# A change to a kernel

A Trainium2 kernel in raw Bass for eight cores. Each change is traced through the code before it is run; then its result is given, and at the end why.

## The inputs

The reference program's inputs, by name, type and shape, before any split over the cores:

~~~text
L0_attn_x: float32 [4, 4096, 2048]
L0_attn_Wq: float32 [2048, 2048]
L0_attn_bq: float32 [2048]
L0_attn_Wk: float32 [2048, 2048]
L0_attn_bk: float32 [2048]
L0_attn_Wv: float32 [2048, 2048]
L0_attn_bv: float32 [2048]
L0_attn_Wo: float32 [2048, 2048]
L0_attn_bo: float32 [2048]
L0_ffn_ln_w: float32 [2048]
L0_ffn_ln_b: float32 [2048]
L0_ffn_W1: float32 [8192, 2048]
L0_ffn_b1: float32 [8192]
L0_ffn_W2: float32 [2048, 8192]
L0_ffn_b2: float32 [2048]
~~~

## The kernel

This version passes the check below. Parts that the changes do not touch are left out, as marked.

~~~python
import math
import numpy as np
import concourse.bass as bass
import concourse.mybir as mybir
F32 = mybir.dt.float32
BF16 = mybir.dt.bfloat16
I32 = mybir.dt.int32
I16 = mybir.dt.int16
I8 = mybir.dt.int8
AF = mybir.ActivationFunctionType
ALU = mybir.AluOpType
AX = mybir.AxisListType
B, S, E, H, D = 4, 4096, 2048, 16, 128
F1 = 8192
T = 2048
KT = E // 128
INVSQ = 1.0 / math.sqrt(D)
EPS = 1e-5
QCLAMP = 2.0 ** -40
EXPMASK = 0x7F800000
INVBASE = 254 << 23
EXPMASK16 = 0x7F80
INVBASE16 = 254 << 7
MAGIC = 12582912.0
RSQ_SEED = 0x5F3759DF
SQ_SEED = 0x1FBD1DF5
GUARD = 1.06
UNITS = ([("V", 0, 0), ("V", 1, 0), ("K", 0, 0), ("Q", 0, 0), ("V", 2, 0), ("K", 1, 0), ("Q", 1, 0),
          ("K", 2, 0), ("Q", 2, 0), ("K", 3, 0), ("Q", 3, 0), ("V", 3, 0)]
         + [("V", 0, 1), ("K", 0, 1), ("K", 1, 1), ("V", 1, 1), ("K", 2, 1), ("K", 3, 1), ("V", 2, 1), ("V", 3, 1)])
PERIODS = [(0, 0), (0, 1), (1, 0), (1, 1), (0, 2), (1, 2), (0, 3), (1, 3)]
for _u in range(2, len(UNITS)):
    PERIODS += [(_u, b) for b in (range(4) if UNITS[_u][2] == 0 else range(4, 8))]
NP_ = len(PERIODS)
NE = 4 * NP_
USLOT = [0, 1, 2] + [k % 2 for k in range(len(UNITS) - 3)]
UUSE = [sum(1 for w in range(u) if USLOT[w] == USLOT[u]) for u in range(len(UNITS))]
ULAST = [max(p for p in range(NP_) if PERIODS[p][0] == u) for u in range(len(UNITS))]
NQ = 128
def period_of(kind, g, b):
    u = UNITS.index((kind, g, 0 if b < 4 else 1))
    return PERIODS.index((u, b))
def pe_order():
    first = [[p for p, (u, b) in enumerate(PERIODS) if u == w] for w in range(len(UNITS))]
    slots = [(first[1][b], s) for b in (0, 1) for s in (1, 3)]
    slots += [(first[u][2], s) for u in (0, 1) for s in (1, 3)]
    slots += [(first[u][b], 3) for u in (2, 3) for b in (1, 3)]
    slots += [(p, 3) for p in first[4]]
    slots += [(p, 3) for p in first[11]]
    slots += [(first[12][0], 3), (first[12][1], 2), (first[12][2], 0), (first[12][2], 3)]
    tiles = {x: 8 + k for k, x in enumerate(slots)}
    due = None
    yield ("T", 0)
    for p, (u, b) in enumerate(PERIODS):
        for s in range(4):
            if 4 * p + s + 1 < 8:
                yield ("T", 4 * p + s + 1)
            yield ("E", 4 * p + s)
            if s == 1 and due is not None:
                yield ("N", due)
                due = None
            if (p, s) in tiles:
                yield ("T", tiles[p, s])
        if UNITS[u][0] != "V":
            due = p
ORDER = list(pe_order())
QAFTER = {}
def _spread():
    slack, done = 0.0, 0
    first = 4 * ULAST[2] + 3
    for n, (what, i) in enumerate(ORDER):
        if what == "E":
            slack += 3.5 - (0.0 if UNITS[PERIODS[i // 4][0]][0] == "V" else 2.4)
            if i < first:
                slack = 0.0
        elif what == "T":
            slack -= 5.0
        elif what == "N":
            slack -= 0.7
        if slack >= 9.3:
            QAFTER[n] = 1
            done += 1
            slack -= 9.3
    return done
QA = _spread()
NC_, ND_ = 8, (8, 5, 5)
NB_ = NQ - QA - NC_ - sum(ND_)
QB = QA + NB_
assert QB % 2 == 0 and QB >= 64
CRING = [0, 1, 2, 3, 4, 5, 7]
RING = [1, 2, 3, 4, 5, 7, 0, 6]
VW = 130
XSLOT = [i % 4 if i < 16 else i % 2 for i in range(32)]
XUSE = [sum(1 for w in range(i) if XSLOT[w] == XSLOT[i]) for i in range(32)]
XPREV = [max([w for w in range(i) if XSLOT[w] == XSLOT[i]], default=None) for i in range(32)]
XLOADS = {j: [i for i in range(32) if XPREV[i] is not None and XPREV[i] - 1 == j] for j in range(-1, 32)}
LASTQ = max(u for u in range(12) if UNITS[u][0] != "V")
def b_chunk(gq):
    return (gq + 1) * NB_ // 64 > gq * NB_ // 64
F1_ORDER = [("F1", 0, 0), ("F1", 0, 1), ("F1", 1, 0), ("F2", 0), ("F1", 1, 1), ("F1", 2, 0), ("F2", 1),
            ("F1", 2, 1), ("F1", 3, 0), ("F2", 2), ("F1", 3, 1), ("F2", 3)]
HALVES = [x[1:] for x in F1_ORDER if x[0] == "F1"]
F2_PARTS = [[(16 * t + e, a) for e in range(16) for a in range(2)] for t in range(3)]
F2_PARTS.append([(48 + 8 * g + e, a) for g in range(2) for a in range(2) for e in range(8)])
F2_SEQ = [x for part in F2_PARTS for x in part]
GSLOT = {(0, 0): 0, (0, 1): 1, (1, 0): 2, (1, 1): 0, (2, 0): 1, (2, 1): 2, (3, 0): 0, (3, 1): 1}
def build():
    nc = bass.Bass("TRN2", target_bir_lowering=False)
    sems = {}
    def sem(name):
        if name not in sems:
            sems[name] = nc.alloc_semaphore(name)
        return sems[name]
    def din(name, shape, dtype=F32):
        return nc.dram_tensor(name, shape, dtype, kind="ExternalInput").ap()
    xs = din("xs", [S, E])
    xT = din("xT", [KT, 128, T])
    wv_u = din("wv_u", [4, 128, KT * 512])
    wk_u = din("wk_u", [4, 128, KT * 512])
    wq_u = din("wq_u", [4, 128, KT * 512])
# ... lines 121 to 123 left out
    bqT = din("bqT", [128, H])
    bkT = din("bkT", [128, H])
# ... lines 126 to 134 left out
    outT = nc.dram_tensor("outT", [KT, 128, T], F32, kind="ExternalOutput").ap()
    def dtmp(name, shape, dtype):
        return nc.dram_tensor(name, shape, dtype, kind="Internal").ap()
    k_t = dtmp("k_t", [H, 128, S], BF16)
    q_t = dtmp("q_t", [H, 128, T], BF16)
# ... lines 140 to 148 left out
    def const(name, shape, dtype):
        size = int(np.prod(shape[1:])) * (2 if dtype in (BF16, I16) else 4)
        t = nc.alloc_sbuf_tensor_at(name, shape, dtype, offset=top[0])
        top[0] += (size + 31) // 32 * 32
        return t
    ident = const("ident", [128, 128], BF16)
    ones = const("ones", [128, 128], BF16)
# ... lines 156 to 175 left out
    KB = 1024
    def at(name, shape, dtype, kb):
        return nc.alloc_sbuf_tensor_at(name, shape, dtype, offset=R0 + int(kb * KB))
# ... lines 179 to 183 left out
    xb = [at("xb_a", [128, E], F32, 152), at("xb_b", [128, E], F32, 160),
          at("xb_c", [128, E], F32, 144), at("xb_d", [128, E], F32, 188.125)]
    xnb = at("xnb", [128, 2, E], BF16, 168)
    stage = at("stage", [128, 2, 4, 4 * VW], BF16, 176)
    sq = at("sq", [128, 4, 512], BF16, 184.125)
    t1 = at("t1", [128, 2, 512], F32, 188.125)
    t2 = at("t2", [128, 2, 512], F32, 192.125)
    nall = at("nall", [128, 4, 48], F32, 184.125)
    cosb = at("cosb", [128, T], BF16, 196.125)
    ssb = at("ssb", [128, T], BF16, 200.125)
    av = at("av", [128, H, T], BF16, 0)
    wos = [at("wo_a", [128, KT, 512], BF16, 64), at("wo_b", [128, KT, 512], BF16, 188)]
    kts = [at("kt_a", [128, S], BF16, 152), at("kt_b", [128, S], BF16, 80)]
    qts = [at("qt_a", [128, T], BF16, 160), at("qt_b", [128, T], BF16, 88)]
# ... lines 198 to 219 left out
    psum = nc.alloc_psum_tensor("psum", [128, 8, 512], F32)
    def bk(i):
        return psum[:, i, :]
    def av_part(s):
        return psum[:, 4 + 2 * s:6 + 2 * s, 0:2 * VW].rearrange("p b (j c) -> p b j c", c=VW)
    def at_part(s):
        return psum[:, 4 + 2 * s:6 + 2 * s, 384:512].bitcast(BF16)
    def ln_slot(i):
        return i if i < 16 else 16 + i % 2
    def tp_half(n):
        return psum[:, 5 + n % 2, :].bitcast(BF16)
    def v_evict_count(e):
        a = sum(1 for x in range(e + 1) if UNITS[PERIODS[x // 4][0]][0] == "V")
        return a, e + 1 - a
    EV = [v_evict_count(e) for e in range(NE)]
    def is_v(e):
        return UNITS[PERIODS[e // 4][0]][0] == "V"
    def wait_evicted(eng, e):
        if is_v(e):
            eng.wait_ge(sem("s_vev"), EV[e][0])
        else:
            eng.wait_ge(sem("v_rope"), EV[e][1])
    def wait_stored(eng, p):
        eng.wait_ge(sem(f"st_done{p % 2}"), 16 * (p // 2 + 1))
    NORMS = [i for what, i in ORDER if what == "N"]
    NCOL = {}
# ... lines 246 to 251 left out
    def bcast_mid(a2d, n, m):
        return bass.AP(a2d.tensor, a2d.offset, [a2d.ap[0], [0, n], [1, m]])
    def bcast_in(a2d, n, m):
        return bass.AP(a2d.tensor, a2d.offset, [a2d.ap[0], [1, n], [0, m]])
    def chunk_src(c):
        src = w1h if c < 64 else w2h
        c = c % 64
        return src[c // 2, :, (c % 2) * 2048:(c % 2 + 1) * 2048]
    NQK = sum(1 for e in range(NE) if not is_v(e))
    with nc.Block() as blk:
        @blk.gpsimd
        def _(g):
            g.memset(ones[:], 1.0).then_inc(sem("g_ones"), 1)
            g.dma_start(ident[:], eye).then_inc(sem("c_id"), 16)
            def load_unit(u):
                kind, grp, _ = UNITS[u]
                src = {"V": wv_u, "K": wk_u, "Q": wq_u}[kind]
                s = USLOT[u]
                for k4 in range(4):
                    done = sem("w_first") if u == 0 and k4 < 2 else sem(f"w_ld{s}")
                    g.dma_start(wsl[s][:, 4 * k4:4 * k4 + 4, :],
                                src[grp, :, k4 * 2048:(k4 + 1) * 2048]).then_inc(done, 16)
            load_unit(0)
            for dst, src, name in ((bq_s, bqT, "c_bq"), (bk_s, bkT, "c_bk"), (bv_s, bvT, "c_bv"),
                                   (bo_s, boT, "c_bo"), (b1_s, b1T, "c_b1"), (b2_s, b2T, "c_b2")):
                g.dma_start(dst[:], src).then_inc(sem(name), 16)
            g.wait_ge(sem("s_xn"), 4)
            load_unit(1)
            g.wait_ge(sem("s_xn"), 10)
            load_unit(2)
            g.dma_start(cosb[:], cosT[:, 0:T]).then_inc(sem("c_cos"), 16)
            g.dma_start(ssb[:], ssT[:, 0:T]).then_inc(sem("c_ss"), 16)
            def rope_sum(e, nr):
                p = e // 4
                g.wait_ge(sem("v_rope"), nr + 1)
                if e % 4 == 0 and p >= 2:
                    wait_stored(g, p - 2)
                g.tensor_tensor(stage[:, p % 2, e % 4, 0:512], t1[:, nr % 2, :], t2[:, nr % 2, :],
                                ALU.add).then_inc(sem("v_st"), 1)
            after = {}
            for u in range(3, len(UNITS)):
                prev = max(w for w in range(u) if USLOT[w] == USLOT[u])
                after.setdefault(4 * ULAST[prev] + 3, []).append(u)
            nr = 0
            for e in range(NE):
                if not is_v(e):
                    rope_sum(e, nr)
                    nr += 1
                for u in after.get(e, ()):
                    g.wait_ge(sem("t_e"), e + 1)
                    load_unit(u)
                if e == 4 * ULAST[LASTQ] + 3:
                    g.dma_start(cosb[:], cosT[:, T:S]).then_inc(sem("c_cos"), 16)
                    g.dma_start(ssb[:], ssT[:, T:S]).then_inc(sem("c_ss"), 16)
                if e == 4 * ULAST[18] - 1:
                    g.wait_ge(sem("v_nm"), len(NORMS))
# ... lines 308 to 313 left out
            def load_wo(wu):
                for k4 in range(4):
                    g.dma_start(wos[wu % 2][:, 4 * k4:4 * k4 + 4, :],
                                wo_u[wu, :, k4 * 2048:(k4 + 1) * 2048]).then_inc(sem(f"wo_ld{wu % 2}"), 16)
# ... lines 318 to 321 left out
            def load_q(c):
                if c >= NQ:
                    return
                g.dma_start(qin[:, c % 2, :], chunk_src(c)).then_inc(sem(f"q_ldp{c % 2}"), 16)
            def after_q(c):
                g.wait_ge(sem("v_q"), c + 1)
                if c % 2 == 1:
                    et, gg = divmod(c // 2 - 32, 2)
                    g.dma_start(w2q[et, :, gg * 4096:(gg + 1) * 4096],
                                qout2[:].rearrange("p a b -> p (a b)")).then_inc(sem("q_st2"), 16)
                load_q(c + 2)
# ... lines 333 to 364 left out
        def _(sy):
            def load_x(i):
                if XPREV[i] is not None:
                    sy.wait_ge(sem("s_xn"), XPREV[i] + 1)
                sy.dma_start(xb[XSLOT[i]][:], xs[i * 128:(i + 1) * 128, :]).then_inc(sem(f"x_ld{XSLOT[i]}"), 16)
            def load_q(c):
                if c >= QB + 2:
                    return
                if c < 2:
                    sy.wait_ge(sem("t_e"), 4 * ULAST[2] + 4)
                sy.dma_start(qin[:, c % 2, :], chunk_src(c)).then_inc(sem(f"q_ld{c % 2}"), 16)
# ... lines 376 to 389 left out
            def load_head(h):
                s = h % 2
                if h >= 2:
                    sy.wait_ge(sem("t_s"), 64 * (h - 1))
                grp = h // 4
                need = ([period_of("K", grp, b) for b in range(8)] + [period_of("Q", grp, b) for b in range(4)]
                        + [period_of("V", grp, b) for b in range(8)])
                for par in range(2):
                    wait_stored(sy, max(p for p in need if p % 2 == par))
                sy.dma_start(kts[s][:], k_t[h]).then_inc(sem(f"k_ld{s}"), 16)
                sy.dma_start(qts[s][:], q_t[h]).then_inc(sem(f"qh_ld{s}"), 16)
                if h >= 2:
                    sy.wait_ge(sem("t_p"), 64 * (h - 1))
                sy.dma_start(vhs[s][:].rearrange("p a b -> p (a b)"), v_h[h]).then_inc(sem(f"v_ld{s}"), 16)
            def load_head0():
                sy.wait_ge(sem("s_tp"), 64)
                load_head(0)
            load_x(0)
            load_x(1)
            sy.wait_ge(sem("w_first"), 32)
            for i in [2, 3] + XLOADS[-1]:
                load_x(i)
            c = 0
            for n, (what, i) in enumerate(ORDER):
                if what == "T":
                    for w in XLOADS[i]:
                        load_x(w)
                if what == "E" and i == 4 * ULAST[2] + 3:
                    load_q(0)
                    load_q(1)
# ... lines 420 to 431 left out
            for par in range(2):
                sy.wait_ge(sem(f"st_done{par}"), 16 * (NP_ // 2))
            sy.wait_ge(sem("v_st"), NQK)
            sy.wait_ge(sem("s_sq"), NQK)
            sy.wait_ge(sem("v_cn"), 1)
            def load_p(m):
                if m >= 1:
                    sy.wait_ge(sem("v_hb"), m)
                sy.dma_start(hf32[:], xs[m * 128:(m + 1) * 128, :]).then_inc(sem("p_ld"), 16)
            load_p(0)
            sy.dma_start(lnw[:], lnw_t).then_inc(sem("c_lnw"), 16)
# ... lines 443 to 456 left out
            def load_xlt(tb, kt):
                if kt == 0 and tb >= 2:
                    sy.wait_ge(sem("t_f"), 64 * (tb - 1))
                sy.dma_start(xlt[tb % 2][:, kt, :],
                             xlq_h[tb * 512:(tb + 1) * 512, kt * 128:(kt + 1) * 128],
                             transpose=True).then_inc(sem(f"xl_ld{tb % 2}"), 16)
            def load_w1(f):
                t_, a = HALVES[f // 32]
                ot = a * 32 + f % 32
                if f >= 4:
                    sy.wait_ge(sem("t_f"), f - 3)
                sy.dma_start(w1t[:, f % 4].rearrange("p a b -> p (a b)"),
                             w1q[ot]).then_inc(sem(f"w1_ld{f % 4}"), 16)
            def load_w2(m):
                r, a = F2_SEQ[m]
                et = r % 16
                if m >= 4:
                    sy.wait_ge(sem("t_w2"), m - 3)
                sy.dma_start(w2t[:, m % 4].rearrange("p a b -> p (a b)"),
                             w2q[et, :, a * 4096:(a + 1) * 4096]).then_inc(sem(f"w2_ld{m % 4}"), 16)
# ... lines 477 to 503 left out
        @blk.tensor
        def _(t):
            t.wait_ge(sem("c_id"), 16)
            t.wait_ge(sem("g_ones"), 1)
            ntp = 0
            for what, i in ORDER:
                if what == "T":
                    t.wait_ge(sem("s_xn"), i + 1)
                    for hf in range(2):
                        if ntp >= 2:
                            t.wait_ge(sem("s_tp"), ntp - 1)
                        dst = tp_half(ntp)
                        for k in range(8):
                            col = (hf * 8 + k) * 128
                            mm = t.transpose(dst[:, k * 128:(k + 1) * 128], xnb[:, i % 2, col:col + 128], ident[:])
                        mm.then_inc(sem("t_tp"), 1)
                        ntp += 1
                elif what == "N":
                    k = NORMS.index(i)
                    t.wait_ge(sem("s_sq"), 4 * (k + 1))
                    if k >= 1:
                        t.wait_ge(sem("v_nm"), k)
                    for j in range(4):
                        mm = t.matmul(psum[32 * j:32 * j + 32, 7, :], ones[:, 0:32], sq[:, j, :], start=True, stop=True)
                    mm.then_inc(sem("t_n"), 1)
                else:
                    e = i
# ... lines 531 to 533 left out
                    if u == 0:
                        t.wait_ge(sem("w_first"), 32)
                    t.wait_ge(sem(f"w_ld{USLOT[u]}"), 64 * (UUSE[u] + 1) - (32 if USLOT[u] == 0 else 0))
                    t.wait_ge(sem("s_tp"), 2 * (4 * b + (s4 + 1 if kind == "V" else 4)))
                    if e >= 5:
                        wait_evicted(t, e - 5)
                    w = wsl[USLOT[u]]
                    for kt in range(KT):
# ... lines 542 to 544 left out
                        else:
                            mm = t.matmul(bk(e % 5), w[:, kt, s4 * 128:(s4 + 1) * 128], xnt[:, b % 6, kt, :],
                                          start=(kt == 0), stop=(kt == KT - 1))
                    mm.then_inc(sem("t_e"), 1)
            for e in range(NE - 5, NE):
                wait_evicted(t, e)
            def back(gq):
                t.wait_ge(sem("v_an"), gq + 1)
                for j in range(4):
                    mm = t.transpose(at_part(gq % 2)[:, j // 2, (j % 2) * 128:(j % 2 + 1) * 128],
                                     an[:, gq % 2, j, :], ident[:])
                mm.then_inc(sem("t_at"), 1)
            for gp in range(1024 + 2):
                if gp < 1024:
                    h, qb, i = gp // 64, (gp // 16) % 4, gp % 16
                    if gp % 64 == 0:
                        t.wait_ge(sem(f"k_ld{h % 2}"), 16 * (h // 2 + 1))
                        t.wait_ge(sem(f"qh_ld{h % 2}"), 16 * (h // 2 + 1))
                    if gp >= 2:
                        t.wait_ge(sem("s_p"), gp - 1)
                    for k in range(2):
                        kc = 2 * i + k
                        mm = t.matmul(bk(2 * (gp % 2) + k), kts[h % 2][:, kc * 128:(kc + 1) * 128],
                                      qts[h % 2][:, qb * 512:(qb + 1) * 512], start=True, stop=True)
                    mm.then_inc(sem("t_s"), 1)
                if gp >= 2:
                    gv = gp - 2
# ... lines 572 to 578 left out
                    for k in range(2):
                        kc = 2 * i + k
                        for j in range(4):
                            mm = t.matmul(out[:, j // 2, j % 2, 0:D + 1],
                                          pt[:, gv % 6, k * 512 + j * 128:k * 512 + (j + 1) * 128],
                                          vhs[h % 2][:, kc, 0:D + 1],
                                          start=(kc == 0 and j % 2 == 0), stop=(kc == 31 and j % 2 == 1))
                    mm.then_inc(sem("t_p"), 1)
                    if i == 11 and gq >= 1:
                        back(gq - 1)
            def bias_part(wu):
                if wu == 0:
                    t.wait_ge(sem("c_bv"), 16)
                    t.wait_ge(sem("v_av"), 64)
                for e4 in range(4):
                    for kt in range(KT):
                        mm = t.matmul(psum[:, 6, 4 * wu + e4:4 * wu + e4 + 1], wos[wu % 2][:, kt, e4 * 128:(e4 + 1) * 128],
                                      bv_s[:, kt:kt + 1], start=(kt == 0), stop=(kt == KT - 1))
                mm.then_inc(sem("t_bv"), 1)
            for wu in range(4):
                t.wait_ge(sem(f"wo_ld{wu % 2}"), 64 * (wu // 2 + 1))
# ... lines 600 to 624 left out
            def wait_bank(n):
                if n < 7:
                    t.wait_ge(sem("s_c"), max(k for k in range(64) if CRING[k % 7] == RING[n]) + 1)
                elif n < 8:
                    t.wait_ge(sem("v_boe"), 1)
                else:
                    kind, k = ev[n - 8]
                    t.wait_ge(sem("s_e1" if kind == "F1" else "s_e2"), k + 1)
            for step in F1_ORDER:
                if step[0] == "F1":
                    tb = step[1]
                    t.wait_ge(sem(f"xl_ld{tb % 2}"), 256 * (tb // 2 + 1))
                    for _ in range(32):
# ... lines 638 to 640 left out
                        for kt in range(KT):
                            mm = t.matmul(bk(RING[n % 8]), w1t[:, f % 4, kt, :], xlt[tb % 2][:, kt, :],
                                          start=(kt == 0), stop=(kt == KT - 1))
                        mm.then_inc(sem("t_f"), 1)
                        ev.append(("F1", f))
                        f += 1
                else:
                    tb = step[1]
                    first = len(ev)
                    for r, a in F2_PARTS[tb]:
# ... lines 651 to 656 left out
                        for k in range(32):
                            mm = t.matmul(bk(RING[n % 8]), w2t[:, m % 4, k, :], gsl[GSLOT[(tb, a)]][:, k, :],
                                          start=(a == 0 and k == 0), stop=(a == 1 and k == 31))
                        mm.then_inc(sem("t_w2"), 1)
                        m += 1
        @blk.scalar
        def _(sc):
            def normalize(i):
                sc.wait_ge(sem("v_ln"), i + 1)
                if i >= 2:
                    sc.wait_ge(sem("t_tp"), 2 * (i - 1))
                sc.activation(xnb[:, i % 2, :], xb[XSLOT[i]][:], AF.Identity,
                              bias=stt[:, ln_slot(i), 5:6], scale=stt[:, ln_slot(i), 4:5]).then_inc(sem("s_xn"), 1)
            def square(e, k):
                if k == 0:
                    sc.wait_ge(sem("c_bq"), 16)
                    sc.wait_ge(sem("c_bk"), 16)
                sc.wait_ge(sem("t_e"), e + 1)
                if k % 4 == 0 and k >= 4:
                    sc.wait_ge(sem("t_n"), k // 4)
                kind, grp, _ = UNITS[PERIODS[e // 4][0]]
                h = 4 * grp + e % 4
                sc.activation(sq[:, k % 4, :], bk(e % 5), AF.Square,
                              bias=(bk_s if kind == "K" else bq_s)[:, h:h + 1]).then_inc(sem("s_sq"), 1)
            def store_kq(p):
                kind, grp, _ = UNITS[PERIODS[p][0]]
                b = PERIODS[p][1]
                sc.wait_ge(sem("v_st"), EV[4 * p + 3][1])
                dst = (k_t if kind == "K" else q_t)[4 * grp:4 * grp + 4, :, b * 512:(b + 1) * 512]
                sc.dma_start(dst.rearrange("h d t -> d h t"),
                             stage[:, p % 2, :, 0:512]).then_inc(sem(f"st_done{p % 2}"), 16)
            normalize(0)
            ntp = nv = nk = non = 0
            held = None
            for what, i in ORDER:
                if what == "T":
# ... lines 693 to 700 left out
                                      tp_half(ntp).rearrange("p (a c) -> p a c", c=128),
                                      AF.Copy).then_inc(sem("s_tp"), 1)
                        ntp += 1
                    if i + 1 < 32:
                        normalize(i + 1)
                elif what == "E":
                    e = i
                    if is_v(e):
# ... lines 709 to 711 left out
                            wait_stored(sc, p - 2)
                        if e % 4 == 0 and (p < 2 or UNITS[PERIODS[p - 2][0]][0] != "V"):
                            if p == 0:
                                sc.wait_ge(sem("g_ones"), 1)
                            sc.activation(stage[:, p % 2].rearrange("p a (j c) -> p a j c", c=VW)[:, :, :, D:VW],
                                          ones[:, 0:32].rearrange("p (a j c) -> p a j c", a=4, j=4),
                                          AF.Copy).then_inc(sem("s_on"), 1)
# ... lines 719 to 724 left out
                        if e % 4 == 3:
# ... lines 726 to 728 left out
                            sc.dma_start(v_h[4 * grp:4 * grp + 4, :, b * 4 * VW:(b + 1) * 4 * VW].rearrange("h p x -> p h x"),
                                         stage[:, p % 2]).then_inc(sem(f"st_done{p % 2}"), 16)
                    else:
                        square(e, nk)
# ... lines 733 to 740 left out
            for gp in range(1024):
# ... lines 742 to 745 left out
                sc.activation(pt[:, gp % 6, :], psum[:, 2 * (gp % 2):2 * (gp % 2) + 2, :].rearrange("p a b -> p (a b)"),
                              AF.Exp, bias=cneg[:, h:h + 1], scale=INVSQ).then_inc(sem("s_p"), 1)
            for n in range(64):
                wu, tb, e4 = n // 16, (n // 4) % 4, n % 4
# ... lines 750 to 794 left out
        def _(v):
            own = [0]
            def mark(ins):
                ins.then_inc(sem("v_own"), 1)
                own[0] += 1
            def mine():
                v.wait_ge(sem("v_own"), own[0])
# ... lines 802 to 817 left out
            def stats(x, k, w):
                for j in range(4):
                    ins = v.bn_stats(bst[:, k, j, :], x[:, j * 512:(j + 1) * 512])
                mark(ins)
                mine()
                mark(v.bn_aggr(stt[:, w, 0:2], bst[:, k].rearrange("p a b -> p (a b)")))
                mine()
                rstd(stt[:, w], stt[:, w, 1:2])
            def layernorm(i):
                w = ln_slot(i)
                v.wait_ge(sem(f"x_ld{XSLOT[i]}"), 16 * (XUSE[i] + 1))
                if i >= 2:
                    v.wait_ge(sem("s_xn"), i - 1)
                stats(xb[XSLOT[i]], i % 2, w)
                v.scalar_tensor_tensor(stt[:, w, 5:6], stt[:, w, 0:1], -1.0, stt[:, w, 4:5],
                                       ALU.mult, ALU.mult).then_inc(sem("v_ln"), 1)
            def quant(c):
                k = c % 2
# ... lines 836 to 861 left out
                v.tensor_tensor(dst[:, :, k * 64:(k + 1) * 64], x8, bcast_mid(qsc[:], 32, 64),
                                ALU.mult).then_inc(sem("v_q"), 1)
            def rope_products(e, nr):
                p = e // 4
                kind, grp, _ = UNITS[PERIODS[p][0]]
                h = 4 * grp + e % 4
                b = PERIODS[p][1] % 4
                cols = slice(b * 512, (b + 1) * 512)
                bias = bk_s if kind == "K" else bq_s
                ps = bk(e % 5)
                v.wait_ge(sem("s_sq"), nr + 1)
                if nr % 2 == 0 and nr == 0:
                    for name in ("c_bq", "c_bk"):
                        v.wait_ge(sem(name), 16)
                half = 1 if PERIODS[p][1] >= 4 else 0
                v.wait_ge(sem("c_cos"), 16 * (half + 1))
                v.wait_ge(sem("c_ss"), 16 * (half + 1))
                k = nr % 2
                if nr >= 2:
                    v.wait_ge(sem("v_st"), nr - 1)
                v.scalar_tensor_tensor(t1[:, k, :], ps, bias[:, h:h + 1], cosb[:, cols], ALU.add, ALU.mult)
                v.scalar_tensor_tensor(t2[0:64, k, :], psum[64:128, e % 5, :], bias[64:128, h:h + 1],
                                       ssb[64:128, cols], ALU.add, ALU.mult)
                v.scalar_tensor_tensor(t2[64:128, k, :], psum[0:64, e % 5, :], bias[0:64, h:h + 1],
                                       ssb[0:64, cols], ALU.add, ALU.mult).then_inc(sem("v_rope"), 1)
            def guard():
                v.wait_ge(sem("nm_ld"), 16)
                for a in range(4):
                    mark(v.tensor_reduce(kqm[:, 0].rearrange("p (g a) -> p a g", a=4)[:, a, :],
                                         nall[:, a, 0:32].rearrange("p (g b) -> p g b", b=8), AX.X, ALU.max))
                    mark(v.tensor_reduce(kqm[:, 1].rearrange("p (g a) -> p a g", a=4)[:, a, :],
                                         nall[:, a, 32:48].rearrange("p (g b) -> p g b", b=4), AX.X, ALU.max))
                mine()
                mark(v.tensor_tensor(kqm[:, 0], kqm[:, 0], kqm[:, 1], ALU.mult))
                mine()
                mark(v.tensor_single_scalar(kqm[:, 1].bitcast(I32), kqm[:, 0].bitcast(I32), 1, ALU.logical_shift_right))
                mine()
                mark(v.tensor_scalar(kqm[:, 0].bitcast(I32), kqm[:, 1].bitcast(I32), 1, SQ_SEED, ALU.mult, ALU.add))
                mine()
                v.tensor_scalar(cneg[:], kqm[:, 0], -INVSQ * GUARD, None, ALU.mult).then_inc(sem("v_cn"), 1)
            layernorm(0)
            layernorm(1)
            nr = c = 0
            for n, (what, i) in enumerate(ORDER):
                if what == "T":
                    if i + 2 < 32:
                        layernorm(i + 2)
                elif what == "E" and not is_v(i):
                    rope_products(i, nr)
# ... lines 911 to 919 left out
                if what == "E" and i == 4 * ULAST[18] + 3:
                    guard()
            def prep(m, part):
                w = 16 + m % 2
                hb3 = hb[:].rearrange("p (j b) -> p j b", b=64)
                if part == 0:
                    v.wait_ge(sem("p_ld"), 16 * (m + 1))
                    mine()
                    mark(v.tensor_scalar(xp[:], hf32[:], stt[:, m, 4:5], stt[:, m, 5:6], ALU.mult, ALU.add))
                    mine()
                    stats(xp, m % 2, w)
                    mark(v.scalar_tensor_tensor(stt[:, w, 5:6], stt[:, w, 0:1], -1.0, stt[:, w, 4:5],
                                                ALU.mult, ALU.mult))
                elif part == 1:
                    if m == 0:
                        v.wait_ge(sem("c_lnw"), 16)
                        v.wait_ge(sem("c_lnb"), 16)
                    mine()
                    mark(v.tensor_scalar(hf32[:], xp[:], stt[:, w, 4:5], stt[:, w, 5:6], ALU.mult, ALU.add))
                    mine()
                    mark(v.tensor_tensor(hf32[:], hf32[:], lnw[:], ALU.mult))
                elif part == 2:
                    mine()
                    v.tensor_tensor(hb[:], hf32[:], lnb[:], ALU.add).then_inc(sem("v_hb"), 1)
                    v.wait_ge(sem("v_hb"), m + 1)
                    mark(v.tensor_reduce(pam[:, 0:64], hb[:].rearrange("p (j b) -> p b j", b=64), AX.X, ALU.max,
                                         apply_absolute_value=True))
                else:
                    mine()
                    mark(v.tensor_single_scalar(psc[:, 0:64].bitcast(I16), pam[:, 0:64].bitcast(I16), EXPMASK16,
                                                ALU.bitwise_and))
                    mine()
                    mark(v.tensor_scalar(psc[:, 0:64], psc[:, 0:64], QCLAMP, 2.0 ** -6, ALU.max, ALU.mult))
                    mine()
                    mark(v.tensor_scalar(piv[:, 0:64].bitcast(I16), psc[:, 0:64].bitcast(I16), -1, INVBASE16,
                                         ALU.mult, ALU.add))
                    mine()
                    mark(v.tensor_tensor(hb3, hb3, bcast_mid(piv[:, 0:64], 32, 64), ALU.mult))
                    mine()
                    mark(v.tensor_scalar(hb[:], hb[:], MAGIC, MAGIC, ALU.add, ALU.subtract))
                    mine()
                    mark(v.tensor_scalar(hb[:], hb[:], 127.0, None, ALU.min))
                    mine()
                    if m >= 1:
                        v.wait_ge(sem("xlq_st"), 16 * m)
                    v.tensor_tensor(xq[:].rearrange("p (j b) -> p j b", b=64), hb3,
                                    bcast_mid(psc[:, 0:64], 32, 64), ALU.mult).then_inc(sem("v_prep"), 1)
            def normalize(gq):
                s = gq % 2
                v.wait_ge(sem("t_p"), 16 * (gq + 1))
                got = av_part(s)
                r4 = rec[:, s, :].rearrange("p (b j) -> p b j", b=2)
                mark(v.reciprocal(r4, got[:, :, :, D]))
                mine()
                if gq >= 2:
                    v.wait_ge(sem("t_at"), gq - 1)
                rb = bass.AP(r4.tensor, r4.offset, [r4.ap[0], [2, 2], [1, 2], [0, D]])
                v.tensor_tensor(an[:, s].rearrange("p (b j) d -> p b j d", b=2), got[:, :, :, 0:D], rb,
                                ALU.mult).then_inc(sem("v_an"), 1)
            def keep(gq):
                h, qb = gq // 4, gq % 4
                v.wait_ge(sem("t_at"), gq + 1)
                v.tensor_copy(av[:, h, qb * 512:(qb + 1) * 512].rearrange("p (b q) -> p b q", b=2),
                              at_part(gq % 2)).then_inc(sem("v_av"), 1)
            for gq in range(64):
                if b_chunk(gq):
                    quant(c)
                    c += 1
                if gq >= 1:
                    keep(gq - 1)
                if gq == 0:
                    normalize(0)
                    prep(0, 0)
                else:
                    prep(gq // 4, gq % 4)
                    normalize(gq)
            keep(63)
            assert c == QB
            for wu in range(4):
                if wu == 3:
                    v.wait_ge(sem("c_bo"), 16)
                    v.wait_ge(sem("t_bv"), 4)
                    v.tensor_tensor(boe[:], psum[:, 6, 0:16], bo_s[:], ALU.add).then_inc(sem("v_boe"), 1)
                for _ in range(NC_ // 4):
                    quant(c)
                    c += 1
            def gquant(hidx, quarter):
# ... lines 1007 to 1027 left out
                mine()
                v.tensor_tensor(x, x, bcast_mid(psc[:], 32, 128), ALU.mult).then_inc(sem("v_gq"), 1)
            def epilogue(r):
                if r == 0:
# ... lines 1032 to 1041 left out
                mine()
                v.tensor_tensor(ob[:, r % 3, :], fo[:], ob[:, r % 3, :], ALU.add).then_inc(sem("v_out"), 1)
            waiting = []
            hidx = r = 0
# ... lines 1046 to 1065 left out
PERM = np.arange(E).reshape(64, 2, 16).transpose(2, 1, 0).reshape(-1)
_ROPE_BASE = 10000.0
def _rope_tables():
    inv_freq = 1.0 / _ROPE_BASE ** (np.arange(0, D, 2, dtype=np.float32) / D)
    pos = np.arange(S, dtype=np.float32)
    freqs = np.outer(pos, inv_freq)
    emb = np.concatenate([freqs, freqs], axis=-1)
    cos = np.cos(emb).astype(np.float32)
    sin = np.sin(emb).astype(np.float32)
    ss = np.concatenate([sin[:, :64], -sin[:, 64:]], axis=1)
    return cos, ss
def _units(w):
    return np.ascontiguousarray(w.T.reshape(KT, 128, 4, 512).transpose(2, 1, 0, 3).reshape(4, 128, KT * 512))
def _cols(b):
    return np.ascontiguousarray(b.reshape(-1, 128).T)
def _stage(inputs, core, shared, cos, ss):
    b, h = core // 2, core % 2
    x = inputs["L0_attn_x"]
    perm = np.concatenate([np.arange(h * T, (h + 1) * T), np.arange((1 - h) * T, (2 - h) * T)])
    d = dict(shared)
    d["xs"] = np.ascontiguousarray(x[b][perm][:, PERM])
    d["xT"] = np.ascontiguousarray(x[b, h * T:(h + 1) * T][:, PERM].T.reshape(KT, 128, T))
    d["cosT"] = np.ascontiguousarray(cos[perm].T)
    d["ssT"] = np.ascontiguousarray(ss[perm].T)
    return d
def kernel(**inputs):
    from concourse.bass_utils import run_bass_kernel_spmd
    inputs = {k: np.ascontiguousarray(np.asarray(v, dtype=np.float32))
              for k, v in inputs.items()}
    w1 = inputs["L0_ffn_W1"].reshape(2, 2, 64, 16, 2, 64, 32).transpose(0, 3, 4, 5, 1, 6, 2)
    w2 = inputs["L0_ffn_W2"][PERM].reshape(16, 2, 64, 2, 128, 32).transpose(0, 3, 4, 1, 5, 2)
    b1 = inputs["L0_ffn_b1"].reshape(2, 128, 32).transpose(1, 0, 2)
    shared = {
        "wq_u": _units(inputs["L0_attn_Wq"][:, PERM]),
        "wk_u": _units(inputs["L0_attn_Wk"][:, PERM]),
        "wv_u": _units(inputs["L0_attn_Wv"][:, PERM]),
        "wo_u": _units(inputs["L0_attn_Wo"][PERM]),
        "w1h": np.ascontiguousarray(w1).reshape(32, 128, 4096),
        "w2h": np.ascontiguousarray(w2).reshape(32, 128, 4096),
        "bqT": _cols(inputs["L0_attn_bq"]),
        "bkT": _cols(inputs["L0_attn_bk"]),
        "bvT": _cols(inputs["L0_attn_bv"]),
        "boT": _cols(inputs["L0_attn_bo"][PERM]),
        "b1T": np.ascontiguousarray(b1).reshape(128, 64),
# ... lines 1110 to 1114 left out
    cos, ss = _rope_tables()
# ... lines 1116 to 1124 left out
~~~

## The check

Each version is built for the chip and then run in the instruction-level simulator with its race detector on. The run must end, and the outputs must be finite and agree with the reference within bounds. A version can fail by a data race, a semaphore race, a deadlock, NaN or inf, wrong values, a read of memory that it has not written, or a refusal by the build. The simulator fills memory that was never written with NaN and refuses most reads of bytes that still belong to an earlier tile.

## Change 1, to the kernel above

~~~diff
--- before.py
+++ after.py
@@ -65,25 +65,26 @@
             due = p
 ORDER = list(pe_order())
 QAFTER = {}
+SPACE = 11.0
 def _spread():
     slack, done = 0.0, 0
     first = 4 * ULAST[2] + 3
     for n, (what, i) in enumerate(ORDER):
         if what == "E":
-            slack += 3.5 - (0.0 if UNITS[PERIODS[i // 4][0]][0] == "V" else 2.4)
+            slack += 3.5 - (0.0 if UNITS[PERIODS[i // 4][0]][0] == "V" else 1.65)
             if i < first:
                 slack = 0.0
         elif what == "T":
             slack -= 5.0
         elif what == "N":
             slack -= 0.7
-        if slack >= 9.3:
+        if slack >= SPACE:
             QAFTER[n] = 1
             done += 1
-            slack -= 9.3
+            slack -= SPACE
     return done
 QA = _spread()
-NC_, ND_ = 8, (8, 5, 5)
+NC_, ND_ = 8, (9, 4, 1)
 NB_ = NQ - QA - NC_ - sum(ND_)
 QB = QA + NB_
 assert QB % 2 == 0 and QB >= 64
@@ -97,6 +98,12 @@
 LASTQ = max(u for u in range(12) if UNITS[u][0] != "V")
 def b_chunk(gq):
     return (gq + 1) * NB_ // 64 > gq * NB_ // 64
+def preps(gq):
+    if gq < 2:
+        return []
+    if gq < 4:
+        return [(0, 2 * gq - 4), (0, 2 * gq - 3)]
+    return [(gq // 4, gq % 4)]
 F1_ORDER = [("F1", 0, 0), ("F1", 0, 1), ("F1", 1, 0), ("F2", 0), ("F1", 1, 1), ("F1", 2, 0), ("F2", 1),
             ("F1", 2, 1), ("F1", 3, 0), ("F2", 2), ("F1", 3, 1), ("F2", 3)]
 HALVES = [x[1:] for x in F1_ORDER if x[0] == "F1"]
@@ -186,8 +193,7 @@
     xnb = at("xnb", [128, 2, E], BF16, 168)
     stage = at("stage", [128, 2, 4, 4 * VW], BF16, 176)
     sq = at("sq", [128, 4, 512], BF16, 184.125)
-    t1 = at("t1", [128, 2, 512], F32, 188.125)
-    t2 = at("t2", [128, 2, 512], F32, 192.125)
+    tt = at("tt", [128, 4, 512], F32, 188.125)
     nall = at("nall", [128, 4, 48], F32, 184.125)
     cosb = at("cosb", [128, T], BF16, 196.125)
     ssb = at("ssb", [128, T], BF16, 200.125)
@@ -239,6 +245,9 @@
             eng.wait_ge(sem("s_vev"), EV[e][0])
         else:
             eng.wait_ge(sem("v_rope"), EV[e][1])
+    def pair_products(n):
+        a, b = (1, 2) if n % 2 == 0 else (2, 1)
+        return tt[:, 0, :], tt[:, a, :], tt[:, b, :], tt[:, 3, :]
     def wait_stored(eng, p):
         eng.wait_ge(sem(f"st_done{p % 2}"), 16 * (p // 2 + 1))
     NORMS = [i for what, i in ORDER if what == "N"]
@@ -261,7 +270,15 @@
     with nc.Block() as blk:
         @blk.gpsimd
         def _(g):
-            g.memset(ones[:], 1.0).then_inc(sem("g_ones"), 1)
+            g.memset(ones[:, 0:64], 1.0).then_inc(sem("g_ones"), 1)
+            g.wait_ge(sem("g_ones"), 5)
+            g.memset(ones[0:64, 64:96], 1.0).then_inc(sem("g_ones"), 1)
+            g.wait_ge(sem("g_ones"), 2)
+            g.memset(ones[0:64, 96:128], 0.0).then_inc(sem("g_ones"), 1)
+            g.wait_ge(sem("g_ones"), 3)
+            g.memset(ones[64:128, 64:96], 0.0).then_inc(sem("g_ones"), 1)
+            g.wait_ge(sem("g_ones"), 4)
+            g.memset(ones[64:128, 96:128], 1.0).then_inc(sem("g_ones"), 1)
             g.dma_start(ident[:], eye).then_inc(sem("c_id"), 16)
             def load_unit(u):
                 kind, grp, _ = UNITS[u]
@@ -277,17 +294,18 @@
                 g.dma_start(dst[:], src).then_inc(sem(name), 16)
             g.wait_ge(sem("s_xn"), 4)
             load_unit(1)
-            g.wait_ge(sem("s_xn"), 10)
+            g.wait_ge(sem("s_xn"), 13)
             load_unit(2)
             g.dma_start(cosb[:], cosT[:, 0:T]).then_inc(sem("c_cos"), 16)
             g.dma_start(ssb[:], ssT[:, 0:T]).then_inc(sem("c_ss"), 16)
-            def rope_sum(e, nr):
+            def rope_sums(e, nr):
                 p = e // 4
                 g.wait_ge(sem("v_rope"), nr + 1)
-                if e % 4 == 0 and p >= 2:
+                if e % 4 == 1 and p >= 2:
                     wait_stored(g, p - 2)
-                g.tensor_tensor(stage[:, p % 2, e % 4, 0:512], t1[:, nr % 2, :], t2[:, nr % 2, :],
-                                ALU.add).then_inc(sem("v_st"), 1)
+                x1c, x1s, x2s, x2c = pair_products(nr // 2)
+                g.tensor_tensor(stage[:, p % 2, e % 4 - 1, 0:512], x1c, x2s, ALU.subtract).then_inc(sem("v_st"), 1)
+                g.tensor_tensor(stage[:, p % 2, e % 4, 0:512], x2c, x1s, ALU.add).then_inc(sem("v_st"), 1)
             after = {}
             for u in range(3, len(UNITS)):
                 prev = max(w for w in range(u) if USLOT[w] == USLOT[u])
@@ -295,7 +313,8 @@
             nr = 0
             for e in range(NE):
                 if not is_v(e):
-                    rope_sum(e, nr)
+                    if e % 2 == 1:
+                        rope_sums(e, nr)
                     nr += 1
                 for u in after.get(e, ()):
                     g.wait_ge(sem("t_e"), e + 1)
@@ -396,8 +415,10 @@
                         + [period_of("V", grp, b) for b in range(8)])
                 for par in range(2):
                     wait_stored(sy, max(p for p in need if p % 2 == par))
-                sy.dma_start(kts[s][:], k_t[h]).then_inc(sem(f"k_ld{s}"), 16)
-                sy.dma_start(qts[s][:], q_t[h]).then_inc(sem(f"qh_ld{s}"), 16)
+                rows = slice(64 * (h % 2), 64 * (h % 2) + 64)
+                for half in range(2):
+                    sy.dma_start(kts[s][64 * half:64 * half + 64], k_t[h // 2 * 2 + half, rows]).then_inc(sem(f"k_ld{s}"), 16)
+                    sy.dma_start(qts[s][64 * half:64 * half + 64], q_t[h // 2 * 2 + half, rows]).then_inc(sem(f"qh_ld{s}"), 16)
                 if h >= 2:
                     sy.wait_ge(sem("t_p"), 64 * (h - 1))
                 sy.dma_start(vhs[s][:].rearrange("p a b -> p (a b)"), v_h[h]).then_inc(sem(f"v_ld{s}"), 16)
@@ -406,14 +427,16 @@
                 load_head(0)
             load_x(0)
             load_x(1)
+            load_x(2)
             sy.wait_ge(sem("w_first"), 32)
-            for i in [2, 3] + XLOADS[-1]:
+            for i in [3] + [w for w in XLOADS[-1] if w < 16]:
                 load_x(i)
             c = 0
             for n, (what, i) in enumerate(ORDER):
                 if what == "T":
                     for w in XLOADS[i]:
-                        load_x(w)
+                        if w < 16:
+                            load_x(w)
                 if what == "E" and i == 4 * ULAST[2] + 3:
                     load_q(0)
                     load_q(1)
@@ -504,7 +527,7 @@
         @blk.tensor
         def _(t):
             t.wait_ge(sem("c_id"), 16)
-            t.wait_ge(sem("g_ones"), 1)
+            t.wait_ge(sem("g_ones"), 5)
             ntp = 0
             for what, i in ORDER:
                 if what == "T":
@@ -524,7 +547,8 @@
                     if k >= 1:
                         t.wait_ge(sem("v_nm"), k)
                     for j in range(4):
-                        mm = t.matmul(psum[32 * j:32 * j + 32, 7, :], ones[:, 0:32], sq[:, j, :], start=True, stop=True)
+                        mm = t.matmul(psum[64 * (j // 2):64 * (j // 2) + 64, 7, :], ones[:, 64:128], sq[:, j, :],
+                                      start=(j % 2 == 0), stop=(j % 2 == 1))
                     mm.then_inc(sem("t_n"), 1)
                 else:
                     e = i
@@ -558,8 +582,8 @@
                 if gp < 1024:
                     h, qb, i = gp // 64, (gp // 16) % 4, gp % 16
                     if gp % 64 == 0:
-                        t.wait_ge(sem(f"k_ld{h % 2}"), 16 * (h // 2 + 1))
-                        t.wait_ge(sem(f"qh_ld{h % 2}"), 16 * (h // 2 + 1))
+                        t.wait_ge(sem(f"k_ld{h % 2}"), 32 * (h // 2 + 1))
+                        t.wait_ge(sem(f"qh_ld{h % 2}"), 32 * (h // 2 + 1))
                     if gp >= 2:
                         t.wait_ge(sem("s_p"), gp - 1)
                     for k in range(2):
@@ -667,6 +691,10 @@
                     sc.wait_ge(sem("t_tp"), 2 * (i - 1))
                 sc.activation(xnb[:, i % 2, :], xb[XSLOT[i]][:], AF.Identity,
                               bias=stt[:, ln_slot(i), 5:6], scale=stt[:, ln_slot(i), 4:5]).then_inc(sem("s_xn"), 1)
+                for w in range(16, 32):
+                    if XPREV[w] == i:
+                        sc.wait_ge(sem("s_xn"), i + 1)
+                        sc.dma_start(xb[XSLOT[w]][:], xs[w * 128:(w + 1) * 128, :]).then_inc(sem(f"x_ld{XSLOT[w]}"), 16)
             def square(e, k):
                 if k == 0:
                     sc.wait_ge(sem("c_bq"), 16)
@@ -686,6 +714,7 @@
                 sc.dma_start(dst.rearrange("h d t -> d h t"),
                              stage[:, p % 2, :, 0:512]).then_inc(sem(f"st_done{p % 2}"), 16)
             normalize(0)
+            normalize(1)
             ntp = nv = nk = non = 0
             held = None
             for what, i in ORDER:
@@ -701,7 +730,9 @@
                                       tp_half(ntp).rearrange("p (a c) -> p a c", c=128),
                                       AF.Copy).then_inc(sem("s_tp"), 1)
                         ntp += 1
-                    if i + 1 < 32:
+                    if i < 6:
+                        normalize(i + 2)
+                    elif 7 <= i < 31:
                         normalize(i + 1)
                 elif what == "E":
                     e = i
@@ -712,7 +743,7 @@
                             wait_stored(sc, p - 2)
                         if e % 4 == 0 and (p < 2 or UNITS[PERIODS[p - 2][0]][0] != "V"):
                             if p == 0:
-                                sc.wait_ge(sem("g_ones"), 1)
+                                sc.wait_ge(sem("g_ones"), 5)
                             sc.activation(stage[:, p % 2].rearrange("p a (j c) -> p a j c", c=VW)[:, :, :, D:VW],
                                           ones[:, 0:32].rearrange("p (a j c) -> p a j c", a=4, j=4),
                                           AF.Copy).then_inc(sem("s_on"), 1)
@@ -826,7 +857,7 @@
             def layernorm(i):
                 w = ln_slot(i)
                 v.wait_ge(sem(f"x_ld{XSLOT[i]}"), 16 * (XUSE[i] + 1))
-                if i >= 2:
+                if i >= 18:
                     v.wait_ge(sem("s_xn"), i - 1)
                 stats(xb[XSLOT[i]], i % 2, w)
                 v.scalar_tensor_tensor(stt[:, w, 5:6], stt[:, w, 0:1], -1.0, stt[:, w, 4:5],
@@ -876,14 +907,13 @@
                 half = 1 if PERIODS[p][1] >= 4 else 0
                 v.wait_ge(sem("c_cos"), 16 * (half + 1))
                 v.wait_ge(sem("c_ss"), 16 * (half + 1))
-                k = nr % 2
                 if nr >= 2:
                     v.wait_ge(sem("v_st"), nr - 1)
-                v.scalar_tensor_tensor(t1[:, k, :], ps, bias[:, h:h + 1], cosb[:, cols], ALU.add, ALU.mult)
-                v.scalar_tensor_tensor(t2[0:64, k, :], psum[64:128, e % 5, :], bias[64:128, h:h + 1],
-                                       ssb[64:128, cols], ALU.add, ALU.mult)
-                v.scalar_tensor_tensor(t2[64:128, k, :], psum[0:64, e % 5, :], bias[0:64, h:h + 1],
-                                       ssb[0:64, cols], ALU.add, ALU.mult).then_inc(sem("v_rope"), 1)
+                x1c, x1s, x2s, x2c = pair_products(nr // 2)
+                by_cos, by_sin = (x1c, x1s) if e % 2 == 0 else (x2c, x2s)
+                v.scalar_tensor_tensor(by_sin, ps, bias[:, h:h + 1], ssb[:, cols], ALU.add, ALU.mult)
+                v.scalar_tensor_tensor(by_cos, ps, bias[:, h:h + 1], cosb[:, cols],
+                                       ALU.add, ALU.mult).then_inc(sem("v_rope"), 1)
             def guard():
                 v.wait_ge(sem("nm_ld"), 16)
                 for a in range(4):
@@ -901,10 +931,13 @@
                 v.tensor_scalar(cneg[:], kqm[:, 0], -INVSQ * GUARD, None, ALU.mult).then_inc(sem("v_cn"), 1)
             layernorm(0)
             layernorm(1)
+            layernorm(2)
             nr = c = 0
             for n, (what, i) in enumerate(ORDER):
                 if what == "T":
-                    if i + 2 < 32:
+                    if i < 5:
+                        layernorm(i + 3)
+                    elif 6 <= i < 30:
                         layernorm(i + 2)
                 elif what == "E" and not is_v(i):
                     rope_products(i, nr)
@@ -987,12 +1020,9 @@
                     c += 1
                 if gq >= 1:
                     keep(gq - 1)
-                if gq == 0:
-                    normalize(0)
-                    prep(0, 0)
-                else:
-                    prep(gq // 4, gq % 4)
-                    normalize(gq)
+                for x in preps(gq):
+                    prep(*x)
+                normalize(gq)
             keep(63)
             assert c == QB
             for wu in range(4):
@@ -1072,8 +1102,8 @@
     emb = np.concatenate([freqs, freqs], axis=-1)
     cos = np.cos(emb).astype(np.float32)
     sin = np.sin(emb).astype(np.float32)
-    ss = np.concatenate([sin[:, :64], -sin[:, 64:]], axis=1)
-    return cos, ss
+    return cos, sin
+PAIRS = np.arange(E).reshape(8, 2, 2, 64).transpose(0, 2, 1, 3).reshape(-1)
 def _units(w):
     return np.ascontiguousarray(w.T.reshape(KT, 128, 4, 512).transpose(2, 1, 0, 3).reshape(4, 128, KT * 512))
 def _cols(b):
@@ -1096,14 +1126,14 @@
     w2 = inputs["L0_ffn_W2"][PERM].reshape(16, 2, 64, 2, 128, 32).transpose(0, 3, 4, 1, 5, 2)
     b1 = inputs["L0_ffn_b1"].reshape(2, 128, 32).transpose(1, 0, 2)
     shared = {
-        "wq_u": _units(inputs["L0_attn_Wq"][:, PERM]),
-        "wk_u": _units(inputs["L0_attn_Wk"][:, PERM]),
+        "wq_u": _units(inputs["L0_attn_Wq"][PAIRS][:, PERM]),
+        "wk_u": _units(inputs["L0_attn_Wk"][PAIRS][:, PERM]),
         "wv_u": _units(inputs["L0_attn_Wv"][:, PERM]),
         "wo_u": _units(inputs["L0_attn_Wo"][PERM]),
         "w1h": np.ascontiguousarray(w1).reshape(32, 128, 4096),
         "w2h": np.ascontiguousarray(w2).reshape(32, 128, 4096),
-        "bqT": _cols(inputs["L0_attn_bq"]),
-        "bkT": _cols(inputs["L0_attn_bk"]),
+        "bqT": _cols(inputs["L0_attn_bq"][PAIRS]),
+        "bkT": _cols(inputs["L0_attn_bk"][PAIRS]),
         "bvT": _cols(inputs["L0_attn_bv"]),
         "boT": _cols(inputs["L0_attn_bo"][PERM]),
         "b1T": np.ascontiguousarray(b1).reshape(128, 64),
~~~

### Trace

1. The diff, hunk by hunk.
- `_spread` and `ND_`: `SPACE` 11.0, weight 1.65, `ND_ = (9, 4, 1)`. This moves QA, NB_ and QB.
- `preps(gq)`: new schedule for `prep`, used in the vector loop over `gq`.
- `t1`, `t2` become `tt` [128, 4, 512] at 188.125 KB; `pair_products` picks its slots.
- `ones`: one memset becomes five, with four waits on `g_ones` in the gpsimd block.
- `s_xn` threshold 10 becomes 13; `rope_sum` becomes `rope_sums`, once per pair.
- `load_head`: k and q loads split into 64-partition halves; tensor waits become 32 per head.
- x loads: tile 2 moves ahead of `w_first`; tiles 16 and up are issued from the scalar queue inside `normalize`.
- tensor and scalar wait for `g_ones` 5; the "N" matmuls use `ones[:, 64:128]` with pairs accumulating in bank 7.
- scalar `normalize` and vector `layernorm` run one tile further ahead for the early tiles.
- `rope_products` writes full-width products; host tables and weights use `sin` and `PAIRS`.

2. Chunk counts. QB = QA + NB_ = 128 - 8 - 14 = 106, which is even and at least 64. `b_chunk` yields at most one chunk per `gq`, so `assert c == QB` needs NB_ of at most 64, that is QA of at least 42. After e = 47 the slack gains are about 6 x 16 x 3.5 = 336 for V and 11 x 16 x 1.85 + 1.85 = 327 for K and Q. The losses are 15 x 5 = 75 for tiles and about 45 x 0.7 = 31.5 for norms. The net of about 557 over 11 gives QA near 50 and NB_ near 56. The assertion holds.

3. `preps`. gq 2 gives parts (0,0),(0,1), gq 3 gives (0,2),(0,3), and gq 4 gives (1,0). All four parts of m = 0 come before m = 1, and gq 63 gives (15,3). Every part is run once.

4. `tt` size: 4 x 512 x 4 = 8192 bytes, 188.125 to 196.125 KB, exactly the old range of `t1` plus `t2`. `cosb` at 196.125 is untouched.

5. The `ones` hunk, run on the gpsimd queue. The first line is `g.memset(ones[:, 0:64], 1.0).then_inc(sem("g_ones"), 1)`, which takes `g_ones` from 0 to 1. The next line is `g.wait_ge(sem("g_ones"), 5)`. Who supplies the other four increments? The remaining printed increments are on the four memsets that follow: `ones[0:64, 64:96]`, `ones[0:64, 96:128]`, `ones[64:128, 64:96]` and `ones[64:128, 96:128]`. All four sit behind that wait in the same engine's stream.
The other waits in the chain read 2, 3 and 4, each the count reached by the memset before it. By that pattern the first one would be met at 1, but it asks for 5. The largest value that can be reached before it is 1.

6. Could another engine raise `g_ones`? In the printed code, tensor has `t.wait_ge(sem("g_ones"), 5)` and scalar has `sc.wait_ge(sem("g_ones"), 5)`; both only wait. No other printed line increments it. Some lines are left out, but the unprinted part of each block gives no sign of touching this semaphore, and the before version incremented it once only. The Trainium skill (the architecture overview) states that each engine has its own instruction stream and that engines synchronize only through semaphores, so gpsimd cannot pass its own wait to reach the later memsets.

7. What stops with it. `g.dma_start(ident[:], eye)` and `load_unit(0)` come after the wait, so `c_id` and `w_first` stay at 0. Tensor stops at `t.wait_ge(sem("c_id"), 16)`, its first line. Sync issues `load_x(0)` to `load_x(2)` and stops at `sy.wait_ge(sem("w_first"), 32)`. Vector runs `layernorm(0)` to `layernorm(2)` on those loads and then needs tile 3, which sync has not issued. Scalar gets through `normalize(0)` and `normalize(1)`, then cannot move past the transposes, since `t_tp` never rises. No engine can advance, on any schedule.

8. Remaining places, briefly. `pair_products`: pair n writes x1s to slot a(n), which equals b(n-1), the x2s slot of the last pair. That slot is read by the first sum of pair n-1, whose increment takes `v_st` to 2n-1. The product at nr = 2n waits `v_st >= nr - 1 = 2n - 1`, so the slot is free, and slot 0 (x1c) was read by the same sum. At nr = 2n+1 the wait is 2n, which covers the second sum and frees slots b(n) and 3. This closes on `v.wait_ge(sem("v_st"), nr - 1)`.

9. `rope_sums(e, nr)` runs for odd e only and waits `v_rope >= nr + 1`, so both halves of the pair are written. `e % 4 == 1` takes the `wait_stored` ahead of the first write of a period. `store_kq` waits for `EV[4 * p + 3][1]` increments, and two per pair still totals one per slot.

10. Pair layout. `PAIRS` puts the first halves of two heads in an even slot and the second halves in the odd one. Partition p then has frequency p % 64, and rows of `sin` repeat over both halves, so x1c - x2s and x2c + x1s are the rotation. `load_head` takes rows 64*(h%2) of slots h//2*2 and +1, which reassembles one head. Two DMAs of 16 per tensor match the 32 in the tensor waits.

11. The "N" step: j = 0 starts and j = 1 accumulates on partitions 0-63, j = 2 and 3 on 64-127. The PSUM page says `first_mm` clears bits only in the quadrants written, so the second pair leaves the first alone. The block pattern in `ones[:, 64:128]` sends the first head to one 32-row group and the second head to the next, summed over x1 and x2.

12. x loads from scalar: `sc.wait_ge(sem("s_xn"), i + 1)` follows the activation that makes that increment, so it is met, and the load lands after the tile was read. `normalize` for tiles: i = 0..5 gives 2..7 and i = 7..30 gives 8..31, each once; `layernorm` covers 3..7 and then 8..31.

13. Weighing. The pairing, layout and count changes close on their own lines. One finding stands: `g.wait_ge(sem("g_ones"), 5)` as the second instruction of the gpsimd queue, with only one increment ahead of it and four behind it. It is met at the start of the run and on every schedule. The forecast is a hang, with gpsimd waiting on itself and the other engines waiting on its loads.

Verdict before the run: it deadlocks (chance of passing: 2 in 100).

### Result

The version deadlocked.

~~~text
DeadlockException: Deadlock detected!
simulate(): machine quiescent with 5 timeline(s) still parked — deadlock:
  Core 0: PL waits for an instruction of its own.
  Core 0: PL is stuck at I-118 (EventSemaphore, just before kernel.py:275): g_ones (Sem100) is 1 and must be >= 5. PL I-119 (Memset, kernel.py:275) would add 1, but comes 1 instruction after this wait, on the same engine; 3 more instructions would add to it.
  Core 0: PE is stuck at I-2509 (EventSemaphore, just before kernel.py:541): c_id (Sem101) is 0 and must be >= 16. PL I-126 (DMACopy, kernel.py:282) would add 16, but comes 8 instructions after I-118, where PL is stuck.
  Core 0: SP is stuck at I-1114 (EventSemaphore, just before kernel.py:388): w_first (Sem102) is 0 and must be >= 32. PL I-127 (DMACopy, kernel.py:289) would add 16, but comes 9 instructions after I-118, where PL is stuck; 1 more instruction would add to it.
  Core 0: ACT is stuck at I-32620 (EventSemaphore, just before kernel.py:729): t_tp (Sem188) is 0 and must be >= 1. PE I-2519 (Matmult, kernel.py:541) would add 1, but comes 10 instructions after I-2509, where PE is stuck; 63 more instructions would add to it.
  Core 0: DVE is stuck at I-38212 (EventSemaphore, just before kernel.py:851): x_ld3 (Sem156) is 0 and must be >= 16. SP I-1115 (DMACopy, kernel.py:388) would add 16, but comes 1 instruction after I-1114, where SP is stuck; 3 more instructions would add to it.
~~~

## Trying a fix

Step 5 of the trace found this fault, and steps 6 and 7 its spread. The message's PL wait at I-118, g_ones at 1 against 5, is that step's `g.wait_ge(sem("g_ones"), 5)`; the c_id, w_first, t_tp and x_ld3 waits follow from it. The chain 2, 3, 4 shows that 1 was due.

~~~diff
--- before.py
+++ after.py
@@ -272,5 +272,5 @@
         def _(g):
             g.memset(ones[:, 0:64], 1.0).then_inc(sem("g_ones"), 1)
-            g.wait_ge(sem("g_ones"), 5)
+            g.wait_ge(sem("g_ones"), 1)
             g.memset(ones[0:64, 64:96], 1.0).then_inc(sem("g_ones"), 1)
             g.wait_ge(sem("g_ones"), 2)
~~~

With the threshold at 1, each of the four waits asks for what the memsets before it supply, so g_ones climbs to 5 in order and the tensor and scalar waits for 5 are met. No count or space total moves. The risk is a second fault hidden so far, since the run stopped before any rotation, norm or head load; the trace closed those places on paper, so a pass is likely. Chance of passing: 88 in 100.

The patched version passed the check.

The run confirms that the wait for 5 was the only fault the check finds; the patched version was not run on a chip. The patch cures the fault and gives up nothing: each memset still waits for the one before it, and the rest of the change stands. The hunks of the change passed together, so none is proven alone. Deleting this wait should also end the hang, since the next wait asks for 2, which the two memsets before it supply, and tensor and scalar wait for all five increments; that was not run.

## Why change 1 failed

Increments that an engine has placed behind its own wait cannot meet that wait: the count must be reached by increments issued before it or by those that other engines supply. The rule comes from the code and the message; the Trainium skill's architecture overview adds that each engine has its own instruction stream and program counter. Before the change one memset filled `ones` with no wait ahead of it in its stream, so no wait could hold back its increment. A chip would hang too: the Trainium skill's page on debugging hangs names an unsatisfiable semaphore wait as a cause of hangs. That is not run.

The trace in hindsight. The forecast was right, and step 5 decided it. Step 7 names the same stops as the message. Step 6 leaned partly on left-out lines; the message settles that doubt, since it counts I-119 and "3 more instructions" as all that would add to `g_ones`. Step 2's slack sum is approximate, but the message places instructions on all five engines, so the build's `assert c == QB` held. Steps 8 to 12 found no second fault, and the patched version keeps those hunks and passed.

To carry over. When one initialisation is split into several chained by waits on the same engine's semaphore, check that each wait asks for no more than the increments issued before it in that stream and any that other engines can add, especially where consumers' thresholds were raised to the new total.
